# A change to a kernel

A Trainium2 kernel in raw Bass. Each change is traced through the code before it is run; then its result is given, and at the end why.

## The inputs

From the reference program:

~~~python
kernel_name = 'mk_early_fusion_d1_tok_img768_r4_755968'
~~~

The reference program's inputs, by name, type and shape:

~~~text
x: float32 [32, 64, 64, 3]
txt: float32 [32, 32, 192]
L0_tok_W: float32 [768, 192]
L0_tok_b: float32 [192]
L0_tok_pos_emb: float32 [16, 192]
L0_attn_Wq: float32 [192, 192]
L0_attn_bq: float32 [192]
L0_attn_Wk: float32 [192, 192]
L0_attn_bk: float32 [192]
L0_attn_Wv: float32 [192, 192]
L0_attn_bv: float32 [192]
L0_attn_Wo: float32 [192, 192]
L0_attn_bo: float32 [192]
L0_ffn_gate_w: float32 [8, 192]
L0_ffn_w13: float32 [8, 1024, 192]
L0_ffn_w2: float32 [8, 192, 512]
L0_ffn_norm_w: float32 [8, 192]
~~~

## The kernel

This version passes the check below. Parts that the changes do not touch are left out, as marked.

~~~python
from contextlib import ExitStack
import numpy as np
import concourse.bass as bass
from concourse import mybir
F32 = mybir.dt.float32
BF16 = mybir.dt.bfloat16
U32 = mybir.dt.uint32
ALU = mybir.AluOpType
ACT = mybir.ActivationFunctionType
AX = mybir.AxisListType
P = 128
B, IMG, PATCH, CH = 32, 64, 16, 3
NPATCH = (IMG // PATCH) ** 2
# ... lines 14 to 16 left out
S = NPATCH + NTXT
D = 192
D0, D1 = P, D - P
HEADS, HD = 12, 16
HG = HEADS // 4
NT = B // 2
HALF = 64
N = B * S
E, H = 8, 512
# ... lines 26 to 33 stand in the diff
assert CAP == 480 and N == 1536
def shape_constants():
    c = {}
    half = D // 2
    inv = (1.0 / np.float32(10000.0) ** (np.arange(half, dtype=np.float32) * np.float32(2.0) / np.float32(D))).astype(np.float32)
    ang = (np.arange(S, dtype=np.float32)[:, None] * inv[None, :]).astype(np.float32)
    cos, sin = np.cos(ang), np.sin(ang)
# ... lines 41 to 44 left out
    causal = np.where(np.tril(np.ones((S, S), bool)), 0.0, -1.0e30).astype(np.float32)
    for lo in (0, HALF):
        for j, scale in ((0, HD ** -0.5), (1, 1.0)):
            rope[lo:lo + S, 0, j] = cos2 * scale
            rope[lo:lo + S, 1, j] = sin2 * scale
        mask[lo:lo + S] = causal
    c["rope"] = rope.reshape(P, -1)
# ... lines 52 to 80 stand in the diff
    fused = nc.dram_tensor("patch_tokens", (B * NPATCH, D), F32, kind="Internal").ap()
    with ExitStack() as ctx:
        def sb(name, shape, dt=F32):
            return ctx.enter_context(nc.sbuf_tensor(name, shape, dt))
        def sem(name):
            return ctx.enter_context(nc.semaphore(name))
        ident_sb = sb("ident_sb", [P, P])
        rope_sb = sb("rope_sb", [P, 2, 2 * D])
        mask_sb = sb("mask_sb", [P, HEADS, S])
        small_sb = sb("small_sb", [P, SMALL])
        orderf_sb = sb("orderf_sb", [P, 2 * P])
        order_sb = sb("order_sb", [P, 2 * P], BF16)
# ... lines 93 to 99 left out
        wo0_sb = sb("wo0_sb", [P, D])
        wo1_sb = sb("wo1_sb", [D1 + 1, D])
        gate_sb = sb("gate_sb", [P, 2, E])
        zero_sb = sb("zero_sb", [P, SPP, ROW])
        h_all = sb("h_all", [P, NT, D])
# ... lines 105 to 117 left out
        mx = sb("mx", [P, HEADS])
        pr = sb("pr", [P, HEADS, 64])
        pT = sb("pT", [P, 2, HEADS // 2, P])
        rden = sb("rden", [P, HEADS])
        att = sb("att", [P, D])
        oT0 = sb("oT0", [P, P])
        oT1 = sb("oT1", [D1 + 1, P])
        st2 = sb("st2", [P, 6])
        mv2 = sb("mv2", [P, 2])
# ... lines 127 to 158 stand in the diff
        nw0_sb = sb("nw0_sb", [P, E])
        nw1_sb = sb("nw1_sb", [D1, E])
        zs = sb("zs", [CR, 2, CC, ROW])
        zn = sb("zn", [CR, CC, D])
        z0 = sb("z0", [P, 2, CAP])
        z1 = sb("z1", [D1, 2, CAP])
        sg = sb("sg", [P, 2, CAP])
        hT = sb("hT", [P, MH, CAP])
        yx = sb("yx", [CR, CC, D])
        yw = sb("yw", [CR, CC, D])
        tok = sb("tok", [CR, 2, CC], U32)
        bank = [ctx.enter_context(nc.psum_tensor(f"bank{i}", [P, 512], F32)) for i in range(8)]
        s_patch = sem("patch_in"); s_tokw = sem("tokw_in"); s_posb = sem("posb_in")
        s_const = sem("const_in"); s_wqkv = sem("wqkv_in"); s_wo = sem("wo_in")
        s_txt = sem("txt_in"); s_slots0 = sem("slots_cleared"); s_ptok_out = sem("patch_tokens_out")
        s_ptok_in = sem("patch_tokens_in"); s_h_out = sem("h_out")
        s_zero = sem("zero_ready"); s_gaps = sem("gaps_ready"); s_ones = sem("ones_ready")
        s_pe_tok = sem("patch_product"); s_posum = sem("pos_bias_sum"); s_ptok = sem("patch_tokens_ready")
        s_order = sem("order_bf16"); s_stat = sem("stats_ready"); s_rstd1 = sem("rstd1_ready")
        s_pre = sem("vector_pre_step")
        s_xn = sem("xn_ready"); s_xt = sem("xn_turned"); s_xT = sem("xT_ready")
        s_qkv = sem("qkv_product"); s_rope = sem("rope_parts"); s_qk = sem("qk_ready")
        s_v = sem("v_ready"); s_qkt = sem("qk_turned"); s_qkT = sem("qkT_ready")
        sA = sem("vector_step_A")
        s_sc = sem("scores"); s_sh = sem("scores_shifted"); s_exp = sem("exp_ready")
        s_pt = sem("probs_turned"); s_pT = sem("pT_ready"); sB = sem("vector_step_B")
        s_scread = sem("scores_read")
# ... lines 186 to 196 stand in the diff
        s_up = sem("up_product"); s_silu = sem("silu_ready"); s_hT = sem("hidden_ready")
        s_down = sem("down_product"); s_yx = sem("y_plus_x"); s_yw = sem("y_weighted")
# ... lines 199 to 211 stand in the diff
            sp.dma_start(tokw_sb[:, :, :], tokw).then_inc(s_tokw, 16)
            sp.dma_start(patch_sb[:, 3:6, :], patches[:, 3:6, :]).then_inc(s_patch, 16)
            sp.dma_start(posb_sb[:, :], posb).then_inc(s_posb, 16)
            sp.dma_start(tokb_sb[:, :], tokb).then_inc(s_posb, 16)
            sp.dma_start(ident_sb[:, :], ident).then_inc(s_const, 16)
            sp.wait_ge(s_gaps, 1)
            tx = txt.rearrange("(t two) s d -> two s t d", two=2)
            for two in range(2):
                at = two * HALF + NPATCH
                sp.dma_start(h_all[at:at + NTXT, :, :], tx[two]).then_inc(s_txt, 16)
            sp.dma_start(rope_sb[:, :, :], rope.rearrange("p (a b) -> p a b", a=2)).then_inc(s_const, 16)
            sp.dma_start(mask_sb[:, :, :], mask.rearrange("p (a b) -> p a b", a=HEADS)).then_inc(s_const, 16)
            sp.dma_start(small_sb[:, :], small).then_inc(s_const, 16)
            sp.dma_start(orderf_sb[:, :], order).then_inc(s_const, 16)
            sp.dma_start(wqkv0_sb[:, :], wqkv[0:P, :]).then_inc(s_wqkv, 16)
            sp.dma_start(wqkv1_sb[:, :], wqkv[P:D + 1, :]).then_inc(s_wqkv, 16)
            sp.dma_start(wo0_sb[:, :], wo[0:P, :]).then_inc(s_wo, 16)
# ... lines 229 to 237 left out
            sp.wait_ge(s_zero, 1)
            sp.dma_start(slots.rearrange("(p r) c -> p r c", p=P), zero_sb[:, :, :]).then_inc(s_slots0, 16)
            sp.dma_start(out[N:N + CAP, :].rearrange("(c p) d -> p c d", p=CR),
                         zero_sb[0:CR, 0:CC, 0:D]).then_inc(s_h_out, 16)
            sp.dma_start(nw0_sb[:, :], normw[0:P, :]).then_inc(s_nw, 16)
            sp.dma_start(nw1_sb[:, :], normw[P:D, :]).then_inc(s_nw, 16)
            def load_weights(e, par):
                sp.dma_start(w13a_sb[:, par, :], w13[bass.ds(e * D, P), :]).then_inc(s_w[par], 16)
                sp.dma_start(w13b_sb[:, par, :], w13[bass.ds(e * D + P, D1), :]).then_inc(s_w[par], 16)
                sp.dma_start(w2_sb[:, par, :, :],
                             w2[bass.ds(e * H, H), :].rearrange("(m p) d -> p m d", p=P)).then_inc(s_w[par], 16)
            def load_slots(e, par):
                sp.dma_start(zs[:, par, :, :],
                             slots[bass.ds(e * CAP, CAP), :].rearrange("(c p) r -> p c r", p=CR)).then_inc(s_zs[par], 16)
            load_weights(0, 0)
            load_weights(1, 1)
            sp.wait_ge(s_x2, NT)
# ... lines 255 to 262 stand in the diff
                for par in range(2):
                    e = pair * 2
                    sp.wait_ge(s_down, 2 * (e + (par - 1)))
                    load_weights(e + par, par)
                    sp.wait_ge(s_yw, CC * (e + (par - 1)))
                    sp.wait_ge(s_tok, e + (par - 1))
                    load_slots(e + par, par)
        @block.tensor
        def _(pe):
# ... lines 272 to 278 left out
            pe.wait_ge(s_const, 16 * 5)
            pe.wait_ge(s_wqkv, 32)
# ... lines 281 to 287 stand in the diff
                        pe.wait_ge(s_rope, i)
                    pe.transpose(bank[4][:, 0:P], xn[:, 0:D0], ident_sb[:, :])
                    pe.transpose(bank[4][0:D1, P:2 * P], xn[:, D0:D], ident_sb[:, :]).then_inc(s_xt, 1)
                if b:
                    pe.wait_ge(s_qkT, 2 * i)
                    if i0 >= 2:
                        pe.wait_ge(s_pT, 2 * (i - 1))
                    q = 1 - par
                    for j in range(4):
                        for g in range(HG):
                            for lo in (0, HALF):
                                mm = pe.matmul(bank[j][lo:lo + HALF, g * S:(g + 1) * S],
                                               qkT[32 * j:32 * j + HD, q, 0, g, lo:lo + HALF],
                                               qkT[32 * j:32 * j + HD, q, 1, g, lo:lo + S],
                                               start=True, stop=True)
                    mm.then_inc(s_sc, 1)
                if c:
# ... lines 305 to 311 stand in the diff
                            w = 2 * (HD + 1)
                            mm = pe.matmul(bank[6][lo:lo + HALF, p * w:(p + 1) * w],
                                           pT[:, par, p, lo:lo + HALF],
# ... lines 315 to 326 stand in the diff
                    x1 = xT1[:, :, :, :].rearrange("p a b c -> p (a b c)")
                    pe.matmul(bank[4][:, 0:2 * D], x0[:, HALF:3 * HALF], wqkv0_sb[:, 0:2 * D], start=True, stop=False)
                    pe.matmul(bank[4][:, 0:2 * D], x1[:, HALF:3 * HALF], wqkv1_sb[:, 0:2 * D], start=False, stop=True)
                    if i0 >= 1:
                        pe.wait_ge(s_v, 4 * i)
                    for two in range(2):
                        o = bank[5][:, two * D:(two + 1) * D]
# ... lines 334 to 347 stand in the diff
                        mm = pe.transpose(bank[p // 3][:, (p % 3) * P:(p % 3 + 1) * P],
                                          pr[:, 2 * p:2 * p + 2, :].rearrange("p a b -> p (a b)"), ident_sb[:, :])
# ... lines 350 to 362 stand in the diff
                        pe.wait_ge(s_scread, i)
                    for r in range(2):
                        for g in range(HG):
# ... lines 366 to 371 stand in the diff
                for c in range(CC):
                    pe.transpose(bank[4][:, c * CR:(c + 1) * CR], zn[:, c, 0:D0], ident_sb[0:CR, 0:CR])
                    mm = pe.transpose(bank[5][0:D1, c * CR:(c + 1) * CR], zn[:, c, D0:D], ident_sb[0:CR, 0:CR])
# ... lines 375 to 402 left out
            with pe.Fori(1, E // 2 - 1) as pair:
                expert(pair * 2, 2, 0, True)
                expert(pair * 2 + 1, 3, 1, True)
            expert(E - 2, E - 2, 0, True)
            expert(E - 1, E - 1, 1, False)
# ... lines 408 to 414 stand in the diff
                        act.wait_ge(s_qkv, i)
                    for n, xT, at in ((P, xT0, 0), (D1, xT1, P)):
                        turned = bank[4][0:n, at:at + P].rearrange("p (a c) -> p a c", a=2)
# ... lines 418 to 442 stand in the diff
                        act.wait_ge(s_pt, 2 * (i - 1))
                    act.activation(pr[:, :, 0:S].rearrange("p (g j) k -> p j g k", j=4),
                                   sm[:, :].rearrange("p (j g k) -> p j g k", j=4, g=HG), ACT.Exp).then_inc(s_exp, 1)
                if a:
                    act.wait_ge(s_qkv, i + 1)
                    if i0 >= 2:
                        act.wait_ge(s_pv, i - 1)
                    for two in range(2):
                        for odd in range(2):
                            lo = odd * HALF
                            act.copy(vbd[lo:lo + HALF, par, two, :, odd, 0:HD],
                                     bank[5][lo:lo + HALF, two * D:(two + 1) * D].rearrange(
                                         "p (a b d) -> p a b d", b=2, d=HD)[:, :, odd, :]).then_inc(s_v, 1)
                if b:
                    for r in range(2):
                        act.wait_ge(s_pt, 2 * (i - 1) + r + 1)
                        if r == 0 and i0 >= 3:
                            act.wait_ge(s_pv, i - 2)
# ... lines 461 to 470 stand in the diff
                        if r == 0 and (i0 >= 2):
                            act.wait_ge(s_sc, i - 1)
                        act.copy(qkT[:, par, r, :, :].rearrange("p a b -> p (a b)"),
                                 bank[2 + r][:, 0:3 * P]).then_inc(s_qkT, 1)
            pipeline(act, iteration)
            def prepare(e, e0, par):
# ... lines 477 to 480 left out
                act.mul(z0[:, par, :], bank[4][:, 0:CAP], nw0_sb[:, bass.ds(idx, 1)]).then_inc(s_z, 1)
                act.mul(z1[:, par, :], bank[5][0:D1, 0:CAP], nw1_sb[:, bass.ds(idx, 1)]).then_inc(s_z, 1)
            def expert(e, e0, par, more):
                for m in range(MH):
# ... lines 485 to 487 left out
                    act.activation(sg[:, m % 2, :], bank[2 * (m % 2)][:, 0:CAP], ACT.Silu).then_inc(s_silu, 1)
                if more:
                    prepare(e + 1, e0 + 1, 1 - par)
                for c in range(CC):
# ... lines 492 to 498 stand in the diff
            expert(1, 1, 1, True)
            with act.Fori(1, E // 2 - 1) as pair:
# ... lines 501 to 505 left out
        def _(dve):
            dve.memset(zero_sb[:, :, :], 0.0).then_inc(s_pre, 1)
            dve.wait_ge(s_pre, 1)
            dve.memset(xT1[D1:D1 + 1, :, :, :], 1.0)
            dve.memset(oT1[D1:D1 + 1, :], 1.0)
# ... lines 511 to 517 stand in the diff
            dve.memset(vbd[HALF:P, :, :, :, 1, HD:HD + 1], 1.0).then_inc(s_ones, 1)
            dve.wait_ge(s_posb, 32)
            dve.tensor_tensor(posb_sb[:, :], posb_sb[:, :], tokb_sb[:, :], ALU.add).then_inc(s_posum, 1)
            dve.wait_ge(s_posum, 1)
            for g in range(4):
                dve.wait_ge(s_pe_tok, g + 1)
                dve.tensor_tensor(ptok_sb[:, g, :], bank[g][:, 0:D], posb_sb[:, :], ALU.add).then_inc(s_ptok, 1)
            dve.wait_ge(s_const, 16 * 5)
            dve.tensor_copy(zero_sb[:, :, ID_COL], small_sb[:, SPARE0:SPARE0 + SPP]).then_inc(s_zero, 1)
            dve.tensor_copy(order_sb[:, :], orderf_sb[:, :]).then_inc(s_order, 1)
# ... lines 528 to 538 left out
            dve.tensor_scalar(ve1[:, :], mv[:, :, 1], LN_EPS, None, ALU.add).then_inc(s_stat, 1)
            dve.wait_ge(s_rstd1, 1)
            def norm1(t, t0):
                if t0 >= 1:
                    dve.wait_ge(s_xt, t)
                dve.tensor_scalar(xn[:, :], h_all[:, bass.ds(t, 1), :].rearrange("p a d -> p (a d)"),
                                  mv[:, bass.ds(t, 1), 0], rstd1[:, bass.ds(t, 1)],
                                  ALU.subtract, ALU.mult).then_inc(s_xn, 1)
            def steps(sem_, name, t):
                k = [0]
                def link(ins, wait=True):
                    k[0] += 1
                    ins.then_inc(sem_, 1)
                    if wait:
                        dve.wait_ge(sem_, STEPS[name] * t + k[0])
                def done():
# ... lines 555 to 563 stand in the diff
                    for j in range(4):
                        ins = dve.tensor_tensor(sm[:, j * HG * S:(j + 1) * HG * S], bank[j][:, 0:HG * S],
                                                mask_sb[:, 0:HG, :].rearrange("p a b -> p (a b)"), ALU.add)
                        if j == 3:
# ... lines 568 to 587 stand in the diff
                        dve.wait_ge(s_qk, i)
                    q2 = bank[4][:, 0:2 * D]
                    dve.tensor_tensor(rc[:, :], q2, rope_sb[:, 0, :], ALU.mult)
                    pairs = q2.rearrange("p (n two) -> p n two", two=2)
                    rs2 = rs[:, :].rearrange("p (n two) -> p n two", two=2)
# ... lines 593 to 663 stand in the diff
                if e0 >= 1:
# ... lines 665 to 667 left out
                dve.tensor_copy(tok[:, par, :], zs[:, par, :, ID_COL]).then_inc(s_tok, 1)
                for c in range(CC):
                    dve.tensor_scalar(zn[:, c, :], zs[:, par, c, 0:D], zs[:, par, c, RMS_COL:RMS_COL + 1],
                                      None, ALU.mult).then_inc(s_zn, 1)
            def expert(e, e0, par, more):
                if more:
                    scale(e + 1, e0 + 1, 1 - par)
                for m in range(MH):
# ... lines 676 to 678 left out
                    dve.tensor_tensor(hT[:, m, :], sg[:, m % 2, :], bank[2 * (m % 2) + 1][:, 0:CAP],
                                      ALU.mult).then_inc(s_hT, 1)
                for r in range(2):
# ... lines 682 to 684 left out
                    dve.tensor_tensor(yx[:, 2 * r:2 * r + 2, :],
                                      bank[6 + r][0:CR, 0:2 * D].rearrange("p (a d) -> p a d", a=2),
                                      zs[:, par, 2 * r:2 * r + 2, 0:D], ALU.add).then_inc(s_yx, 1)
# ... lines 688 to 696 left out
        def _(pool):
            pool.memset(h_all[32:64, :, :], 0.0)
            pool.memset(h_all[96:P, :, :], 0.0).then_inc(s_gaps, 1)
            pool.wait_ge(s_const, 16 * 5)
# ... lines 701 to 720 stand in the diff
                        pool.wait_ge(s_qkt, 2 * i)
# ... lines 722 to 743 stand in the diff
                pool.wait_ge(s_tok, e + 1)
                if e >= 1:
                    pool.wait_ge(s_add, 64 * e)
                for c in range(CC):
                    pool.wait_ge(s_yw, CC * e + c + 1)
                    pool.indirect_dma_start(
                        out=out, out_offset=bass.IndirectOffsetOnAxis(ap=tok[:, e % 2, c:c + 1], axis=0),
                        in_=yw[:, c, :], in_offset=None,
                        bounds_check=N + CAP - 1, oob_is_err=True, compute_op=ALU.add).then_inc(s_add, 16)
# ... lines 753 to 755 left out
def kernel(x, txt, L0_tok_W, L0_tok_b, L0_tok_pos_emb, L0_attn_Wq, L0_attn_bq, L0_attn_Wk, L0_attn_bk,
# ... lines 757 to 763 left out
    arrays = {
        "patches": flat.transpose(1, 0, 2),
        "txt": a["txt"],
        "posb": np.tile(a["L0_tok_pos_emb"], (P // NPATCH, 1)),
        "tokb": np.tile(a["L0_tok_b"][None, :], (P, 1)),
# ... lines 769 to 789 left out
~~~

## The check

Each version is built for the chip and then run in the instruction-level simulator with its race detector on. The run must end, and the outputs must be finite and agree with the reference within bounds. A version can fail by a data race, a semaphore race, a deadlock, NaN or inf, wrong values, a read of memory that it has not written, or a refusal by the build. The simulator fills memory that was never written with NaN and refuses most reads of bytes that still belong to an earlier tile.

## Change 1, to the kernel above

~~~diff
--- before.py
+++ after.py
@@ -26,8 +26,8 @@
 MH = H // P
 CAP = -(-5 * 2 * N // (4 * E))
 CC, CR = 4, CAP // 4
-ROW = D + 4
-W_COL, ID_COL, RMS_COL = D, D + 1, D + 2
+ROW = D + E + 2
+W_COL, ID_COL, RMS_COL = D, D + E, D + E + 1
 SPP = E * CAP // P
 FAR = 1.0e5
 LN_EPS, RMS_EPS = 1e-5, 1e-6
@@ -52,29 +52,28 @@
     c["mask"] = np.tile(mask, (1, HEADS))
     live = np.zeros(P, bool)
     live[:S] = live[HALF:HALF + S] = True
-    rev = np.tile(np.arange(E, 0, -1, dtype=np.float32), (P, 1))
+    experts = np.tile(np.arange(E, dtype=np.float32), (P, 1))
     gap = np.where(live, 0.0, FAR).astype(np.float32)[:, None]
     ids = np.full((P, NT), FAR, np.float32)
     for t in range(NT):
         ids[0:S, t] = (2 * t) * S + np.arange(S)
         ids[HALF:HALF + S, t] = (2 * t + 1) * S + np.arange(S)
     power = np.full((P, NT), -0.5, np.float32)
-    power = np.concatenate([power, np.full((P, 1), RMS_EPS, np.float32), np.full((P, 2), 2.0, np.float32)], axis=1)
+    power = np.concatenate([power, np.full((P, 2), RMS_EPS / 4, np.float32)], axis=1)
     spare = (N + np.arange(E * CAP) % CAP).reshape(P, SPP).astype(np.float32)
-    c["small"] = np.concatenate([rev, gap, power, ids, spare], axis=1)
+    c["small"] = np.concatenate([experts, gap, power, ids, spare], axis=1)
     before = (np.arange(P)[:, None] < np.arange(P)[None, :]) & live[:, None]
     every = np.repeat(live[:, None], P, axis=1)
     c["order"] = np.concatenate([before, every], axis=1).astype(np.float32)
     c["ident"] = np.eye(P, dtype=np.float32)
     return c
-REV0, GAP0, POW0 = 0, E, E + 1
+EXP0, GAP0, POW0 = 0, E, E + 1
 EPS0 = POW0 + NT
-TWO0 = EPS0 + 1
-IDS0 = TWO0 + 2
+IDS0 = EPS0 + 2
 SPARE0 = IDS0 + NT
 SMALL = SPARE0 + SPP
 PEEL = 6
-STEPS = {"B": 1, "C": 4, "D": 22}
+STEPS = {"B": 1, "C": 1, "R1": 3, "R2": 8}
 def build(nc, patches, txt, posb, tokb, tokw, wqkv, wo, gate, w13, w2, normw,
           rope, mask, small, order, ident, out):
     slots = nc.dram_tensor("slots", (E * CAP, ROW), F32, kind="Internal").ap()
@@ -127,32 +126,30 @@
         ve2 = sb("ve2", [P, 1])
         rstd2 = sb("rstd2", [P, 1])
         x2 = sb("x2", [P, 2, D])
+        rows = sb("rows", [P, 4, ROW])
         x2T0 = sb("x2T0", [P, P])
         x2T1 = sb("x2T1", [D1, P])
         squares = sb("squares", [P, D])
-        ssq = sb("ssq", [P, 1])
-        ms = sb("ms", [P, 1])
-        rms = sb("rms", [P, 1])
+        ssq = sb("ssq", [P, 2])
+        ms = sb("ms", [P, 2])
         lg = sb("lg", [P, E])
-        lg2 = sb("lg2", [P, E])
-        top = sb("top", [P, 2])
-        cand = sb("cand", [P, 2, E])
-        rank = sb("rank", [P, 2])
-        hot = sb("hot", [P, 2, E])
-        hots = sb("hots", [P, E], BF16)
-        pos = sb("pos", [P, E])
+        top = sb("top", [P, 2, E])
+        choice = sb("choice", [P, 2, E], U32)
+        chosen = sb("chosen", [P, 4])
+        hot = sb("hot", [P, 2, 2, E])
+        hots = sb("hots", [P, 2, E], BF16)
         count = sb("count", [P, E])
-        posk = sb("posk", [P, 2, E])
-        pk = sb("pk", [P, 2])
-        base = sb("base", [P, 2])
-        over = sb("over", [P, 2])
-        keep = sb("keep", [P, 2])
-        gapd = sb("gapd", [P, 1])
-        ratio = sb("ratio", [P, 1])
-        total = sb("total", [P, 1])
-        wts = sb("wts", [P, 2])
-        slot = sb("slot", [P, 2, 2], U32)
-        row = sb("row", [P, 2, 2, ROW])
+        pos = sb("pos", [P, 2, E])
+        posk = sb("posk", [P, 2, 2, E])
+        pk = sb("pk", [P, 4])
+        base = sb("base", [P, 4])
+        over = sb("over", [P, 4])
+        gapd = sb("gapd", [P, 2])
+        ratio = sb("ratio", [P, 2])
+        total = sb("total", [P, 2])
+        wts = sb("wts", [P, 2, 2])
+        wk = sb("wk", [P, 2, 2, E])
+        slot = sb("slot", [P, 4], U32)
         w13a_sb = sb("w13a_sb", [P, 2, 2 * H])
         w13b_sb = sb("w13b_sb", [D1, 2, 2 * H])
         w2_sb = sb("w2_sb", [P, 2, MH, D])
@@ -186,11 +183,14 @@
         s_pv = sem("values_product"); s_att = sem("attention_ready"); s_ot = sem("attention_turned")
         s_oT = sem("oT_ready"); s_proj = sem("projection"); s_var2 = sem("variance2_ready")
         s_rstd2 = sem("rstd2_ready"); s_x2 = sem("x2_ready"); sC = sem("vector_step_C")
+        s_res = sem("residual_added"); s_st2 = sem("statistics2"); s_mv2 = sem("mean_variance2")
         s_x2t = sem("x2_turned"); s_x2T = sem("x2T_ready"); s_ssq = sem("square_sum")
         s_ms = sem("mean_square"); s_rms = sem("rms_ready"); s_gate = sem("logits")
-        s_diff = sem("logit_gap"); s_ratio = sem("ratio_ready"); s_hots = sem("hots_ready")
-        s_pos = sem("positions"); s_slot = sem("slot_ready"); s_rowx = sem("row_x_ready"); s_rowid = sem("row_index_ready")
-        s_disp = [sem("dispatched_even"), sem("dispatched_odd")]; sD = sem("vector_step_D")
+        s_lg = sem("logits_copied"); s_top = sem("logits_sorted"); s_choice = sem("choice_ready")
+        s_chosen = sem("chosen_ready"); s_diff = sem("logit_gap"); s_ratio = sem("ratio_ready")
+        s_hots = sem("hots_ready"); s_pos = sem("positions"); s_slot = sem("slot_ready")
+        s_disp = sem("dispatched"); sR1 = sem("vector_step_R1")
+        sR2 = sem("vector_step_R2"); s_rowx = sem("row_x_ready")
         s_w = [sem("expert_weights_even"), sem("expert_weights_odd")]; s_nw = sem("norm_w_in")
         s_zs = [sem("slots_in_even"), sem("slots_in_odd")]
         s_zn = sem("z_scaled"); s_zt = sem("z_turned"); s_z = sem("z_ready")
@@ -199,13 +199,16 @@
         s_tok = sem("token_index"); s_add = sem("added")
         block = ctx.enter_context(nc.Block())
         def pipeline(eng, iteration):
+            def stages(i):
+                return ([0 <= i - k < NT for k in range(5)]
+                        + [i % 2 == 1 and 5 <= i <= NT + 3, i % 2 == 0 and 6 <= i <= NT + 4])
             for i in range(PEEL):
-                iteration(i, i, i % 2, *[i >= k for k in range(4)])
-            with eng.Fori(PEEL // 2, NT // 2 - 1) as turn:
-                iteration(turn * 2, PEEL, 0, True, True, True, True)
-                iteration(turn * 2 + 1, PEEL, 1, True, True, True, True)
-            for i in range(NT - 2, NT + 3):
-                iteration(i, i, i % 2, *[i - k < NT for k in range(4)])
+                iteration(i, i // 2, i, i % 4, *stages(i))
+            with eng.Fori(PEEL // 4, NT // 4 - 1) as turn:
+                for k in range(PEEL, PEEL + 4):
+                    iteration(turn * 4 + (k - 4), turn * 2 + (k // 2 - 2), PEEL, k % 4, *stages(k))
+            for i in range(NT - 2, NT + 5):
+                iteration(i, i // 2, i, i % 4, *stages(i))
         @block.sync
         def _(sp):
             sp.dma_start(patch_sb[:, 0:3, :], patches[:, 0:3, :]).then_inc(s_patch, 16)
@@ -255,8 +258,7 @@
             ho = out[0:N, :].rearrange("(b s) d -> b s d", s=S).rearrange("(t two) s d -> two s t d", two=2)
             for two in range(2):
                 sp.dma_start(ho[two], h_all[two * HALF:two * HALF + S, :, :]).then_inc(s_h_out, 16)
-            for par in range(2):
-                sp.wait_ge(s_disp[par], 32 * NT // 2)
+            sp.wait_ge(s_disp, 32 * NT)
             load_slots(0, 0)
             load_slots(1, 1)
             with sp.Fori(1, E // 2) as pair:
@@ -281,7 +283,8 @@
             pe.wait_ge(s_wo, 64)
             pe.wait_ge(s_ones, 1)
             pe.wait_ge(s_ptok, 4)
-            def iteration(i, i0, par, a, b, c, d):
+            def iteration(i, half, i0, quad, a, b, c, d, m, r1, r2):
+                par = quad % 2
                 if a:
                     pe.wait_ge(s_xn, i + 1)
                     if i0 >= 1:
@@ -305,7 +308,7 @@
                     pe.wait_ge(s_pT, 2 * (i - 1))
                     pe.wait_ge(s_v, 4 * (i - 1))
                     if i0 >= 3:
-                        pe.wait_ge(s_x2, i - 2)
+                        pe.wait_ge(s_res, i - 2)
                     for p in range(HEADS // 2):
                         for two in range(2):
                             lo = two * HALF
@@ -315,12 +318,6 @@
                                            vbd[:, par, two, p, :, :].rearrange("p a b -> p (a b)"),
                                            start=True, stop=True)
                     mm.then_inc(s_pv, 1)
-                if d:
-                    pe.wait_ge(s_x2, i - 2)
-                    if i0 >= 4:
-                        pe.wait_ge(s_slot, i - 3)
-                    pe.transpose(bank[7][:, 0:P], x2[:, 1 - par, 0:D0], ident_sb[:, :])
-                    pe.transpose(bank[7][0:D1, P:2 * P], x2[:, 1 - par, D0:D], ident_sb[:, :]).then_inc(s_x2t, 1)
                 if a:
                     pe.wait_ge(s_xT, i + 1)
                     x0 = xT0[:, :, :, :].rearrange("p a b c -> p (a b c)")
@@ -334,14 +331,24 @@
                         pe.matmul(o, x0[:, two * P:(two + 1) * P], wqkv0_sb[:, 2 * D:3 * D], start=True, stop=False)
                         mm = pe.matmul(o, x1[:, two * P:(two + 1) * P], wqkv1_sb[:, 2 * D:3 * D], start=False, stop=True)
                     mm.then_inc(s_qkv, 1)
-                if c:
-                    pe.wait_ge(s_att, i - 1)
-                    pe.transpose(bank[6][:, 0:P], att[:, 0:D0], ident_sb[:, :])
-                    pe.transpose(bank[6][0:D1, P:2 * P], att[:, D0:D], ident_sb[:, :]).then_inc(s_ot, 1)
+                if r1:
+                    pe.wait_ge(s_hots, half - 1)
+                    pe.wait_ge(s_lg, i - 3)
+                    p0 = 2 * P
+                    pe.matmul(bank[7][:, p0:p0 + E], order_sb[:, 0:P], hots[:, 0, :], start=True, stop=True)
+                    pe.matmul(bank[7][:, p0 + E:p0 + 2 * E], order_sb[:, 0:P], hots[:, 1, :], start=True, stop=False)
+                    pe.matmul(bank[7][:, p0 + E:p0 + 2 * E], order_sb[:, P:2 * P], hots[:, 0, :], start=False, stop=True)
+                    pe.matmul(bank[7][:, p0 + 2 * E:p0 + 3 * E], order_sb[:, P:2 * P], hots[:, 0, :], start=True, stop=False)
+                    pe.matmul(bank[7][:, p0 + 2 * E:p0 + 3 * E], order_sb[:, P:2 * P], hots[:, 1, :],
+                              start=False, stop=True).then_inc(s_pos, 1)
                 if d:
-                    pe.wait_ge(s_x2T, i - 2)
-                    pe.matmul(bank[7][:, 0:E], x2T0[:, :], gate_sb[:, 0, :], start=True, stop=False)
-                    pe.matmul(bank[7][:, 0:E], x2T1[:, :], gate_sb[0:D1, 1, :], start=False, stop=True).then_inc(s_gate, 1)
+                    pe.wait_ge(s_x2, i - 2)
+                    if i0 >= 4:
+                        pe.wait_ge(s_lg, i - 3)
+                    if i0 >= 6 and not par:
+                        pe.wait_ge(sR2, STEPS["R2"] * (half - 3) + 2)
+                    pe.transpose(bank[7][:, 0:P], x2[:, 1 - par, 0:D0], ident_sb[:, :])
+                    pe.transpose(bank[7][0:D1, P:2 * P], x2[:, 1 - par, D0:D], ident_sb[:, :]).then_inc(s_x2t, 1)
                 if b:
                     pe.wait_ge(s_exp, i)
                     for p in range(HEADS // 2):
@@ -350,13 +357,9 @@
                         if p % 3 == 2:
                             mm.then_inc(s_pt, 1)
                 if c:
-                    pe.wait_ge(s_oT, i - 1)
-                    pe.matmul(bank[6][:, 0:D], oT0[:, :], wo0_sb[:, :], start=True, stop=False)
-                    pe.matmul(bank[6][:, 0:D], oT1[:, :], wo1_sb[:, :], start=False, stop=True).then_inc(s_proj, 1)
-                if d:
-                    pe.wait_ge(s_hots, i - 2)
-                    pe.matmul(bank[7][:, 0:E], order_sb[:, 0:P], hots[:, :], start=True, stop=True)
-                    pe.matmul(bank[7][:, E:2 * E], order_sb[:, P:2 * P], hots[:, :], start=True, stop=True).then_inc(s_pos, 1)
+                    pe.wait_ge(s_att, i - 1)
+                    pe.transpose(bank[6][:, 0:P], att[:, 0:D0], ident_sb[:, :])
+                    pe.transpose(bank[6][0:D1, P:2 * P], att[:, D0:D], ident_sb[:, :]).then_inc(s_ot, 1)
                 if a:
                     pe.wait_ge(s_qk, i + 1)
                     if b:
@@ -366,6 +369,14 @@
                             mm = pe.transpose(bank[2 + r][:, g * P:(g + 1) * P],
                                               qk[:, r, 4 * g:4 * g + 4, :].rearrange("p a b -> p (a b)"), ident_sb[:, :])
                         mm.then_inc(s_qkt, 1)
+                if d:
+                    pe.wait_ge(s_x2T, i - 2)
+                    pe.matmul(bank[7][:, 0:E], x2T0[:, :], gate_sb[:, 0, :], start=True, stop=False)
+                    pe.matmul(bank[7][:, 0:E], x2T1[:, :], gate_sb[0:D1, 1, :], start=False, stop=True).then_inc(s_gate, 1)
+                if c:
+                    pe.wait_ge(s_oT, i - 1)
+                    pe.matmul(bank[6][:, 0:D], oT0[:, :], wo0_sb[:, :], start=True, stop=False)
+                    pe.matmul(bank[6][:, 0:D], oT1[:, :], wo1_sb[:, :], start=False, stop=True).then_inc(s_proj, 1)
             pipeline(pe, iteration)
             def turn(e, par):
                 pe.wait_ge(s_zn, CC * (e + 1))
@@ -408,7 +419,8 @@
         @block.scalar
         def _(act):
             act.wait_ge(s_ones, 1)
-            def iteration(i, i0, par, a, b, c, d):
+            def iteration(i, half, i0, quad, a, b, c, d, m, r1, r2):
+                par = quad % 2
                 if a:
                     act.wait_ge(s_xt, i + 1)
                     if i0 >= 1:
@@ -418,25 +430,20 @@
                         ins = act.copy(xT[0:n, :, :, :], turned.unsqueeze(2).to_broadcast([n, 2, 2, HALF]))
                     ins.then_inc(s_xT, 1)
                 if d:
-                    act.wait_ge(s_x2t, i - 2)
-                    if i0 >= 4:
-                        act.wait_ge(s_gate, i - 3)
-                    act.copy(x2T0[:, :], bank[7][:, 0:P])
-                    act.copy(x2T1[:, :], bank[7][0:D1, P:2 * P]).then_inc(s_x2T, 1)
-                    if i0 >= 4:
-                        act.wait_ge(s_ms, i - 3)
-                    act.activation(squares[:, :], x2[:, 1 - par, :], ACT.Square, scale=2.0 * D ** -0.5,
-                                   accum_out=ssq[:, :]).then_inc(s_ssq, 1)
+                    act.wait_ge(s_x2, i - 2)
                     if i0 >= 5:
-                        act.wait_ge(s_disp[1 - par], 16 * (i - 3 - (1 - par)))
-                    act.copy(row[:, 1 - par, :, 0:D],
-                             x2[:, 1 - par, :].unsqueeze(1).to_broadcast([P, 2, D])).then_inc(s_rowx, 1)
-                if c:
-                    act.wait_ge(s_ot, i - 1)
-                    if i0 >= 3:
-                        act.wait_ge(s_proj, i - 2)
-                    act.copy(oT0[:, :], bank[6][:, 0:P])
-                    act.copy(oT1[0:D1, :], bank[6][0:D1, P:2 * P]).then_inc(s_oT, 1)
+                        act.wait_ge(s_ms, i - 4)
+                    act.activation(squares[:, :], x2[:, 1 - par, :], ACT.Square, scale=D ** -0.5,
+                                   accum_out=ssq[:, 1 - par:2 - par]).then_inc(s_ssq, 1)
+                    if i0 >= 6:
+                        act.wait_ge(s_disp, 32 * (i - 6))
+                    act.copy(rows[:, (quad + 1) % 4, 0:D],
+                             x2[:, 1 - par, :]).then_inc(s_rowx, 1)
+                if r1:
+                    act.wait_ge(s_diff, half - 1)
+                    if i0 >= 6:
+                        act.wait_ge(sR2, STEPS["R2"] * (half - 2))
+                    act.activation(ratio[:, :], gapd[:, :], ACT.Exp).then_inc(s_ratio, 1)
                 if b:
                     act.wait_ge(s_sh, i)
                     if i0 >= 2:
@@ -461,10 +468,17 @@
                         act.copy(pT[:, 1 - par, 3 * r:3 * r + 3, :].rearrange("p a b -> p (a b)"),
                                  bank[r][:, 0:3 * P]).then_inc(s_pT, 1)
                 if d:
-                    act.wait_ge(s_diff, i - 2)
+                    act.wait_ge(s_x2t, i - 2)
                     if i0 >= 4:
-                        act.wait_ge(s_slot, i - 3)
-                    act.activation(ratio[:, :], gapd[:, :], ACT.Exp).then_inc(s_ratio, 1)
+                        act.wait_ge(s_gate, i - 3)
+                    act.copy(x2T0[:, :], bank[7][:, 0:P])
+                    act.copy(x2T1[:, :], bank[7][0:D1, P:2 * P]).then_inc(s_x2T, 1)
+                if c:
+                    act.wait_ge(s_ot, i - 1)
+                    if i0 >= 3:
+                        act.wait_ge(s_proj, i - 2)
+                    act.copy(oT0[:, :], bank[6][:, 0:P])
+                    act.copy(oT1[0:D1, :], bank[6][0:D1, P:2 * P]).then_inc(s_oT, 1)
                 if a:
                     for r in range(2):
                         act.wait_ge(s_qkt, 2 * i + r + 1)
@@ -492,7 +506,7 @@
                     act.wait_ge(s_yx, 2 * e + c // 2 + 1)
                     if e0 >= 1 and c == 0:
                         act.wait_ge(s_add, 64 * e)
-                    act.mul(yw[:, c, :], yx[:, c, :], zs[:, par, c, W_COL:W_COL + 1]).then_inc(s_yw, 1)
+                    act.mul(yw[:, c, :], yx[:, c, :], zs[:, par, c, bass.ds(e + W_COL, 1)]).then_inc(s_yw, 1)
             act.wait_ge(s_nw, 32)
             prepare(0, 0, 0)
             expert(0, 0, 0, True)
@@ -511,7 +525,6 @@
             dve.memset(qk[:, :, :, :], 0.0)
             dve.memset(pr[:, :, :], 0.0)
             dve.memset(count[:, :], 0.0)
-            dve.memset(row[:, :, :, ROW - 1:ROW], 0.0)
             dve.memset(vbd[:, :, :, :, :, :], 0.0).then_inc(s_pre, 1)
             dve.wait_ge(s_pre, 2)
             dve.memset(vbd[0:HALF, :, :, :, 0, HD:HD + 1], 1.0)
@@ -555,9 +568,68 @@
                     assert k[0] == STEPS[name], (name, k[0])
                 return link, done
             norm1(0, 0)
-            def iteration(i, i0, par, a, b, c, d):
+            def iteration(i, half, i0, quad, a, b, c, d, m, r1, r2):
+                par = quad % 2
+                if d:
+                    dve.wait_ge(s_rstd2, i - 2)
+                    if i0 >= 5:
+                        dve.wait_ge(s_rowx, i - 4)
+                        dve.wait_ge(s_x2t, i - 4)
+                    dve.tensor_scalar(x2[:, 1 - par, :], h_all[:, bass.ds(i - 3, 1), :].rearrange("p a d -> p (a d)"),
+                                      mv2[:, 0:1], rstd2[:, :], ALU.subtract, ALU.mult).then_inc(s_x2, 1)
+                if m:
+                    q = par
+                    dve.wait_ge(s_gate, i - 3)
+                    dve.tensor_copy(lg[:, :], bank[7][:, 0:E]).then_inc(s_lg, 1)
+                    dve.wait_ge(s_ones, 1)
+                    dve.wait_ge(s_lg, i - 3)
+                    dve.max(top[:, q, :], lg[:, :]).then_inc(s_top, 1)
+                    dve.wait_ge(s_ones, 1)
+                    dve.wait_ge(s_top, i - 3)
+                    dve.max_index(choice[:, q, :], top[:, q, :], lg[:, :]).then_inc(s_choice, 1)
+                    dve.wait_ge(s_choice, i - 3)
+                    dve.tensor_copy(chosen[:, 2 * q:2 * q + 2], choice[:, q, 0:2]).then_inc(s_chosen, 1)
+                    if r1:
+                        dve.wait_ge(s_chosen, i - 3)
+                if r1:
+                    link, done = steps(sR1, "R1", half - 2)
+                    dve.tensor_tensor(gapd[:, :], top[:, :, 1], top[:, :, 0], ALU.subtract).then_inc(s_diff, 1)
+                    ex = small_sb[:, EXP0:EXP0 + E].unsqueeze(1).to_broadcast([P, 4, E])
+                    link(dve.tensor_tensor(hot[:, :, :, :].rearrange("p a b e -> p (a b) e"), ex,
+                                           chosen[:, :].unsqueeze(2).to_broadcast([P, 4, E]), ALU.is_equal))
+                    dve.tensor_tensor(hots[:, :, :], hot[:, :, 0, :], hot[:, :, 1, :], ALU.add).then_inc(s_hots, 1)
+                    link(dve.tensor_scalar(base[:, :], chosen[:, :], float(CAP), small_sb[:, GAP0:GAP0 + 1],
+                                           ALU.mult, ALU.add), wait=False)
+                    link(dve.tensor_copy(over[:, :], chosen[:, :]), wait=False)
+                    done()
+                if r2:
+                    link, done = steps(sR2, "R2", half - 3)
+                    dve.wait_ge(s_pos, half - 2)
+                    p0 = 2 * P
+                    link(dve.tensor_tensor(pos[:, :, :], bank[7][:, p0:p0 + 2 * E].rearrange("p (a e) -> p a e", a=2),
+                                           count[:, :].unsqueeze(1).to_broadcast([P, 2, E]), ALU.add))
+                    link(dve.tensor_tensor(count[:, :], bank[7][:, p0 + 2 * E:p0 + 3 * E], count[:, :], ALU.add), wait=False)
+                    dve.tensor_tensor(posk[:, :, :, :], hot[:, :, :, :],
+                                      pos[:, :, :].unsqueeze(2).to_broadcast([P, 2, 2, E]), ALU.mult)
+                    dve.wait_ge(s_ratio, half - 2)
+                    link(dve.tensor_scalar(total[:, :], ratio[:, :], 1.0, None, ALU.add))
+                    link(dve.tensor_reduce(pk[:, :], posk[:, :, :, :].rearrange("p a b e -> p (a b) e"), AX.X, ALU.add),
+                         wait=False)
+                    link(dve.reciprocal(wts[:, :, 0], total[:, :]))
+                    link(dve.tensor_tensor(base[:, :], base[:, :], pk[:, :], ALU.add), wait=False)
+                    dve.tensor_tensor(wts[:, :, 1], wts[:, :, 0], ratio[:, :], ALU.mult)
+                    link(dve.tensor_scalar(over[:, :], pk[:, :], float(CAP), FAR, ALU.is_ge, ALU.mult))
+                    if i0 >= 6:
+                        dve.wait_ge(s_disp, 64 * (half - 3))
+                    dve.tensor_tensor(slot[:, :],
+                                      over[:, :], base[:, :], ALU.add)
+                    link(dve.tensor_tensor(wk[:, :, :, :], hot[:, :, :, :],
+                                           wts[:, :, :].unsqueeze(3).to_broadcast([P, 2, 2, E]), ALU.mult))
+                    dve.tensor_tensor(rows[:, (quad + 2) % 4:(quad + 2) % 4 + 2, W_COL:W_COL + E], wk[:, :, 0, :], wk[:, :, 1, :],
+                                      ALU.add).then_inc(s_slot, 1)
+                    done()
                 if b:
-                    linkb, doneb = steps(sB, "B", i - 1)
+                    link, done = steps(sB, "B", i - 1)
                     dve.wait_ge(s_sc, i)
                     if i0 >= 2:
                         dve.wait_ge(s_exp, i - 1)
@@ -568,20 +640,10 @@
                             ins.then_inc(s_scread, 1)
                     dve.wait_ge(s_scread, i)
                     sm3 = sm[:, :].rearrange("p (h k) -> p h k", k=S)
-                    linkb(dve.tensor_reduce(mx[:, :], sm3, AX.X, ALU.max))
+                    link(dve.tensor_reduce(mx[:, :], sm3, AX.X, ALU.max))
                     dve.tensor_tensor(sm3, sm3, mx[:, :].unsqueeze(2).to_broadcast([P, HEADS, S]),
                                       ALU.subtract).then_inc(s_sh, 1)
-                    doneb()
-                if c:
-                    link, done = steps(sC, "C", i - 2)
-                    dve.wait_ge(s_pv, i - 1)
-                    o4 = bank[6][:, 0:HEADS * (HD + 1)].rearrange("p (h d) -> p h d", h=HEADS)
-                    link(dve.reciprocal(rden[:, :], o4[:, :, HD]))
-                    if i0 >= 3:
-                        dve.wait_ge(s_ot, i - 2)
-                    dve.tensor_tensor(att[:, :].rearrange("p (h d) -> p h d", h=HEADS), o4[:, :, 0:HD],
-                                      rden[:, :].unsqueeze(2).to_broadcast([P, HEADS, HD]),
-                                      ALU.mult).then_inc(s_att, 1)
+                    done()
                 if a:
                     dve.wait_ge(s_qkv, i + 1)
                     if i0 >= 1:
@@ -593,71 +655,33 @@
                     sn2 = rope_sb[:, 1, :].rearrange("p (n two) -> p n two", two=2)
                     dve.tensor_tensor(rs2[:, :, 0], pairs[:, :, 1], sn2[:, :, 0], ALU.mult)
                     dve.tensor_tensor(rs2[:, :, 1], pairs[:, :, 0], sn2[:, :, 1], ALU.mult).then_inc(s_rope, 1)
-                rev = small_sb[:, REV0:REV0 + E]
+                if c:
+                    link, done = steps(sC, "C", i - 2)
+                    dve.wait_ge(s_pv, i - 1)
+                    o4 = bank[6][:, 0:HEADS * (HD + 1)].rearrange("p (h d) -> p h d", h=HEADS)
+                    link(dve.reciprocal(rden[:, :], o4[:, :, HD]))
+                    if i0 >= 3:
+                        dve.wait_ge(s_ot, i - 2)
+                    dve.tensor_tensor(att[:, :].rearrange("p (h d) -> p h d", h=HEADS), o4[:, :, 0:HD],
+                                      rden[:, :].unsqueeze(2).to_broadcast([P, HEADS, HD]),
+                                      ALU.mult).then_inc(s_att, 1)
+                if a and i0 + 1 < NT:
+                    norm1(i + 1, i0 + 1)
                 if c:
                     dve.wait_ge(s_proj, i - 1)
                     ht = h_all[:, bass.ds(i - 2, 1), :].rearrange("p a d -> p (a d)")
-                    link(dve.tensor_tensor(ht, bank[6][:, 0:D], ht, ALU.add))
-                if a and i0 + 1 < NT:
-                    norm1(i + 1, i0 + 1)
-                if c:
-                    link(dve.bn_stats(st2[:, :], ht))
-                if d:
-                    linkd, doned = steps(sD, "D", i - 3)
-                    dve.wait_ge(s_gate, i - 2)
-                    linkd(dve.tensor_copy(lg[:, :], bank[7][:, 0:E]), wait=False)
-                if c:
-                    link(dve.bn_aggr(mv2[:, :], st2[:, :]))
+                    dve.tensor_tensor(ht, bank[6][:, 0:D], ht, ALU.add).then_inc(s_res, 1)
+                    dve.wait_ge(s_ones, 1)
+                    dve.wait_ge(s_res, i - 1)
+                    dve.bn_stats(st2[:, :], ht).then_inc(s_st2, 1)
+                    dve.wait_ge(s_ones, 1)
+                    dve.wait_ge(s_st2, i - 1)
+                    dve.bn_aggr(mv2[:, :], st2[:, :]).then_inc(s_mv2, 1)
+                    dve.wait_ge(s_mv2, i - 1)
                     if i0 >= 3:
                         dve.wait_ge(s_rstd2, i - 2)
                     dve.tensor_scalar(ve2[:, :], mv2[:, 1:2], LN_EPS, None, ALU.add).then_inc(s_var2, 1)
                     done()
-                if d:
-                    t = i - 3
-                    dve.wait_ge(sD, STEPS["D"] * t + 1)
-                    linkd(dve.tensor_reduce(top[:, 0:1], lg[:, :], AX.X, ALU.max))
-                    linkd(dve.scalar_tensor_tensor(cand[:, 0, :], lg[:, :], top[:, 0:1], rev, ALU.is_ge, ALU.mult))
-                    linkd(dve.tensor_reduce(rank[:, 0:1], cand[:, 0, :], AX.X, ALU.max))
-                    linkd(dve.tensor_scalar(hot[:, 0, :], rev, rank[:, 0:1], None, ALU.is_equal))
-                    linkd(dve.scalar_tensor_tensor(lg2[:, :], hot[:, 0, :], -1.0e30, lg[:, :], ALU.mult, ALU.add))
-                    linkd(dve.tensor_reduce(top[:, 1:2], lg2[:, :], AX.X, ALU.max))
-                    if i0 >= 4:
-                        dve.wait_ge(s_ratio, i - 3)
-                    dve.tensor_tensor(gapd[:, :], top[:, 1:2], top[:, 0:1], ALU.subtract).then_inc(s_diff, 1)
-                    linkd(dve.scalar_tensor_tensor(cand[:, 1, :], lg2[:, :], top[:, 1:2], rev, ALU.is_ge, ALU.mult))
-                    linkd(dve.tensor_reduce(rank[:, 1:2], cand[:, 1, :], AX.X, ALU.max))
-                    linkd(dve.tensor_scalar(hot[:, 1, :], rev, rank[:, 1:2], None, ALU.is_equal))
-                    dve.tensor_tensor(hots[:, :], hot[:, 0, :], hot[:, 1, :], ALU.add).then_inc(s_hots, 1)
-                    linkd(dve.tensor_scalar(base[:, :], rank[:, :], -float(CAP), float(CAP * E), ALU.mult, ALU.add))
-                    dve.wait_ge(s_ratio, i - 2)
-                    linkd(dve.tensor_scalar(total[:, :], ratio[:, :], 1.0, None, ALU.add))
-                    linkd(dve.reciprocal(wts[:, 0:1], total[:, :]))
-                    linkd(dve.tensor_tensor(wts[:, 1:2], wts[:, 0:1], ratio[:, :], ALU.mult))
-                if c:
-                    dve.wait_ge(s_rstd2, i - 1)
-                    if i0 >= 4:
-                        dve.wait_ge(s_rowx, i - 3)
-                        dve.wait_ge(s_x2t, i - 3)
-                        dve.wait_ge(s_ssq, i - 3)
-                    dve.tensor_scalar(x2[:, par, :], ht, mv2[:, 0:1], rstd2[:, :], ALU.subtract,
-                                      ALU.mult).then_inc(s_x2, 1)
-                if d:
-                    dve.wait_ge(s_pos, i - 2)
-                    linkd(dve.tensor_tensor(pos[:, :], bank[7][:, 0:E], count[:, :], ALU.add))
-                    linkd(dve.tensor_tensor(count[:, :], bank[7][:, E:2 * E], count[:, :], ALU.add))
-                    linkd(dve.tensor_tensor(posk[:, :, :], hot[:, :, :],
-                                            pos[:, :].unsqueeze(1).to_broadcast([P, 2, E]), ALU.mult))
-                    linkd(dve.tensor_reduce(pk[:, :], posk[:, :, :], AX.X, ALU.add))
-                    linkd(dve.tensor_scalar(over[:, :], pk[:, :], float(CAP), FAR, ALU.is_ge, ALU.mult))
-                    linkd(dve.tensor_scalar(keep[:, :], pk[:, :], float(CAP), None, ALU.is_lt))
-                    linkd(dve.tensor_tensor(base[:, :], base[:, :], pk[:, :], ALU.add))
-                    q = 1 - par
-                    if i0 >= 5:
-                        dve.wait_ge(s_disp[q], 16 * (t - q))
-                    linkd(dve.tensor_tensor(row[:, q, :, W_COL], wts[:, :], keep[:, :], ALU.mult))
-                    dve.scalar_tensor_tensor(slot[:, q, :], over[:, :], small_sb[:, GAP0:GAP0 + 1], base[:, :],
-                                             ALU.add, ALU.add).then_inc(s_slot, 1)
-                    doned()
             pipeline(dve, iteration)
             def scale(e, e0, par):
                 dve.wait_ge(s_zs[par], 8 * (e - par) + 16)
@@ -701,20 +725,21 @@
             pool.wait_ge(s_stat, 1)
             pool.tensor_tensor(rstd1[:, :], ve1[:, :], small_sb[:, POW0:POW0 + NT], ALU.pow).then_inc(s_rstd1, 1)
             pool.wait_ge(s_slots0, 16)
-            def iteration(i, i0, par, a, b, c, d):
-                t, q = i - 3, 1 - par
+            def iteration(i, half, i0, quad, a, b, c, d, m, r1, r2):
+                par = quad % 2
                 if d:
+                    q = 1 - par
                     pool.wait_ge(s_ssq, i - 2)
-                    pool.tensor_tensor(ms[:, :], ssq[:, :], small_sb[:, EPS0:EPS0 + 1], ALU.add).then_inc(s_ms, 1)
+                    pool.tensor_tensor(ms[:, q:q + 1], ssq[:, q:q + 1], small_sb[:, EPS0:EPS0 + 1],
+                                       ALU.add).then_inc(s_ms, 1)
                     pool.wait_ge(s_ms, i - 2)
-                    pool.tensor_tensor(rms[:, :], ms[:, :], small_sb[:, POW0:POW0 + 1], ALU.pow).then_inc(s_rms, 1)
-                    if i0 >= 5:
-                        pool.wait_ge(s_disp[q], 16 * (t - q))
-                    pool.wait_ge(s_rms, i - 2)
-                    pool.tensor_tensor(row[:, q, :, RMS_COL], rms[:, :].to_broadcast([P, 2]),
-                                       small_sb[:, TWO0:TWO0 + 2], ALU.mult)
-                    pool.tensor_copy(row[:, q, :, ID_COL],
-                                     small_sb[:, bass.ds(t + IDS0, 1)].to_broadcast([P, 2])).then_inc(s_rowid, 1)
+                    if i0 >= 6:
+                        pool.wait_ge(s_disp, 32 * (i - 6))
+                        pool.wait_ge(s_ms, i - 2)
+                    r = (quad + 1) % 4
+                    pool.tensor_copy(rows[:, r, ID_COL:ID_COL + 1], small_sb[:, bass.ds(i + (IDS0 - 3), 1)])
+                    pool.tensor_tensor(rows[:, r, RMS_COL:RMS_COL + 1], ms[:, q:q + 1],
+                                       small_sb[:, POW0:POW0 + 1], ALU.pow).then_inc(s_rms, 1)
                 if a:
                     pool.wait_ge(s_rope, i + 1)
                     if i0 >= 1:
@@ -722,22 +747,23 @@
                     pool.tensor_tensor(qk[:, :, :, 0:HD].rearrange("p a h d -> p (a h) d"),
                                        rc[:, :].rearrange("p (h d) -> p h d", d=HD),
                                        rs[:, :].rearrange("p (h d) -> p h d", d=HD), ALU.add).then_inc(s_qk, 1)
+                for t, q in ([(i - 6, par)] if i0 >= 6 else []) + ([(i - 5, 1)] if i0 == NT + 4 else []):
+                    pool.wait_ge(s_slot, half - 2)
+                    pool.wait_ge(s_ones, 1)
+                    pool.wait_ge(s_rms, t + 1)
+                    pool.wait_ge(s_rowx, t + 1)
+                    for k in range(2):
+                        pool.indirect_dma_start(
+                            out=slots, out_offset=bass.IndirectOffsetOnAxis(
+                                ap=slot[:, 2 * q + k:2 * q + k + 1], axis=0),
+                            in_=rows[:, (quad + 2 + (q - par)) % 4, :], in_offset=None,
+                            bounds_check=E * CAP - 1, oob_is_err=False).then_inc(s_disp, 16)
                 if c:
                     pool.wait_ge(s_var2, i - 1)
                     if i0 >= 3:
                         pool.wait_ge(s_x2, i - 2)
                     pool.tensor_tensor(rstd2[:, :], ve2[:, :], small_sb[:, POW0:POW0 + 1],
                                        ALU.pow).then_inc(s_rstd2, 1)
-                if d:
-                    pool.wait_ge(s_ones, 1)
-                    pool.wait_ge(s_rowid, i - 2)
-                    pool.wait_ge(s_rowx, i - 2)
-                    pool.wait_ge(s_slot, i - 2)
-                    for k in range(2):
-                        pool.indirect_dma_start(
-                            out=slots, out_offset=bass.IndirectOffsetOnAxis(ap=slot[:, q, k:k + 1], axis=0),
-                            in_=row[:, q, k, :], in_offset=None,
-                            bounds_check=E * CAP - 1, oob_is_err=False).then_inc(s_disp[q], 16)
             pipeline(pool, iteration)
             pool.wait_ge(s_h_out, 48)
             for e in range(E):
~~~

### Trace

1. The hunks in order:
- Constants: `ROW` 196 to 202, `W_COL` 192, `ID_COL` 200, `RMS_COL` 201.
- `small`: expert ids replace `rev`, eps becomes two columns, the 2.0 columns go. `STEPS` changes.
- Buffers: `rows[P,4,ROW]`, with paired `top`, `choice`, `chosen`, `hot`, `slot`. New semaphores, one `s_disp`.
- `pipeline`: four iterations per turn, seven stage flags.
- SP: one wait on `s_disp`.
- PE: stage order changes, `r1` matmuls go to bank 7 columns 256:280.
- ACT: `ssq`, `rows` and `ratio` move; the weight column becomes `e + W_COL`.
- DVE: `d`, `m`, `r1`, `r2` come first, `a` precedes `c`, the `row` memset goes.
- Pool: rms goes straight into `rows`, dispatch runs three iterations later.

2. Do the loops cover every iteration? Peeled i=0..5. `Fori(1, 3)` gives turn 1: i=6..9 and turn 2: 10..13, with half = 2·turn + (k//2−2) = 3,3,4,4 at turn 1, and quad = i%4. Tail 14..20. `r1` runs at 5,7,..,19 and `r2` at 6,8,..,20, eight each. Tile 15 passes `m` at 19. Complete.

3. Do columns and shapes agree? `small` is 8+1+16+2+16+30 = 73, and `SMALL` is 8+1+16+2+16+30. The old RMS was 2/sqrt(4·mean + 1e-6); the new is 1/sqrt(mean + 0.25e-6), identical. `i + (IDS0 - 3)` is tile i−3. `zero_sb` grows 720 bytes per partition, other growth is small, and the unseen allocations prevent a total.

4. Is each row slot right? ACT and Pool write `(quad + 1) % 4`, that is (i−3)%4. R2 at even i writes weights at `(quad + 2) % 4` and the next, tiles i−6 and i−5. Dispatch reads `(quad + 2 + (q - par)) % 4`; at i=20 the extra tile 15 gives slot 3. All agree. Weights, x, id and rms occupy disjoint columns, and `s_slot`, `s_rowx` and `s_rms` gate the read.

5. Can the shared `s_disp` pass early? The Trainium skill's DMA page warns that two in-flight DMAs on one semaphore can fill each other's count. At iteration i, tile i−7's row slot is reused and the wait is `32 * (i - 6)`, exactly tiles 0..i−7. Pool executes that wait in `d` before issuing tile i−6, so no later increment can stand in. At i=7: 32, tile 0 only. At i=18: 384. After `d` ends, i=19 issues tile 13 with tile 12 possibly in flight; the next wait is DVE's 64·7=448 at i=20, the whole sum, and tiles 14 and 15 need `s_slot` 8, incremented after it. SP waits 512, everything. The early-pass question closes by issue order plus full sums.

6. Are the routing steps ordered on DVE? `m` waits `s_lg`, `s_top`, `s_choice` between dependants; `r1` adds `s_chosen`. R1 links: hot, base, over = 3. R2 links: pos 1, count 2, total 3, pk 4, reciprocal 5, base 6, over 7, wk 8. `posk` has no increment, but total's wait stands behind it and the skill's PSUM page states the VectorE queue is strict FIFO. Reciprocal's wait likewise follows pk; over's wait follows base and `wts[:, :, 1]`; wk's wait precedes the row sum. Base from R1 is read after several waited R2 instructions. Counts match `STEPS`.

7. Are the cross-engine reuses covered? `gapd` is rewritten at i=7 after R2 at 6 waited `s_ratio` 1. `ratio` is rewritten at i=7 after `sR2` reaches 8. `hots` is rewritten after R2 waited `s_pos`. `ssq` column 1−par is rewritten at i=5 after `s_ms` 1. The dropped `s_ssq` wait before `x2`: `s_rowx` is incremented by a later ACT instruction, and the same FIFO statement covers the squares read. `x2` also waits `s_x2t`.

8. Can bank 7 collide? The skill forbids two engines on one bank and quadrant, whatever the columns. PE `r1` waits `s_hots`, which follows the preceding R2's bank reads, and `s_lg` i−3, after the logits copy. ACT's turned copies precede gate through `s_x2T`. At even i, R2 reads positions while PE could begin transposes; `pe.wait_ge(sR2, STEPS["R2"] * (half - 3) + 2)` holds them until pos and count finished: value 2 at i=6. Odd transposes wait `s_lg`. DVE's R2 reads follow `m`'s gate wait.

9. Do the `start=True` clears destroy sums? Each accumulating pair completes before the next begins, so clearing bits harms nothing; data in columns 256:280 remains through the transposes and gate. Tile 2t+1 gets before·hots1 + every·hots0 and count gets both totals, the right order of positions.

10. Does bank 6 still hold? Values wait `s_res` i−2, after DVE's last projection read; `s_att` and `s_oT` order the middle.

11. Is there a cycle? In iteration i, DVE `d`, `m`, `r1`, `r2` need only PE, ACT and Pool results from i−1. Then scores feed `b`, qkv feeds `a`, pv feeds `c`. PE needs `s_hots`, `s_exp`, `s_att`, `s_qk`, `s_x2T`, `s_oT` in turn; ACT gives exp, pT, x2T, oT in matching order. Pool's qk precedes dispatch, and its rstd2 waits x2 i−2, produced at the head of DVE's iteration. `x2` waits rstd2 from i−1. No cycle appears.

12. Are values and operands sound? `max` yields eight descending values from eight logits; U32 indices convert to fp32 ids. The softmax pair is 1/(1+r) and r/(1+r). Without `keep`, overflow still gets FAR in `slot`, beyond the bound, and is skipped. Dead rows carry FAR through GAP0 and the order matrix masks them. Expert e reads its own weight column. `chosen` is fully written by i=5 (i=4 and i=5). Pool touches SBUF only.

13. Weighed: no step found a fault. The riskiest access is R2's bank 7 read beside PE's next transposes, closed by the `sR2 ... + 2` wait; next is `s_disp`, closed by Pool's wait before each steady-state dispatch. A pass is forecast; the residue lies in builder acceptance of the new DVE forms.

Verdict before the run: it passes the check (chance of passing: 80 in 100).

### Result

The version passed the check.

## Why change 1 passed

A near version failed with a data race:

~~~text
PsumBankConflict: PSUM bank conflict (core 0): Activation READ(bank7) and the earlier PE WRITE(bank7) both use PSUM bank 7, partitions 0-31, and nothing orders them: the earlier instruction is PE instruction #327 and engine Activation is only synchronized with PE instructions through #322.
Prior Instruction I-582 :  PE Matmult out=[dt.float32@bank7_set+272:[[512, 128], [1, 8]]] in=[dt.bfloat16@hots_set+8:[[16, 128], [1, 8]], dt.bfloat16@order_sb_set+128:[[256, 128], [1, 128]]] start_tensor_calc=False stop_tensor_calc=True tile_size=(128, 128) tile_position=(0, 0)  update:S[positions]++1
[cut]
~~~

From that version to this one:

~~~diff
--- before.py
+++ after.py
@@ -332,4 +332,14 @@
                         mm = pe.matmul(o, x1[:, two * P:(two + 1) * P], wqkv1_sb[:, 2 * D:3 * D], start=False, stop=True)
                     mm.then_inc(s_qkv, 1)
+                if r1:
+                    pe.wait_ge(s_hots, half - 1)
+                    pe.wait_ge(s_lg, i - 3)
+                    p0 = 2 * P
+                    pe.matmul(bank[7][:, p0:p0 + E], order_sb[:, 0:P], hots[:, 0, :], start=True, stop=True)
+                    pe.matmul(bank[7][:, p0 + E:p0 + 2 * E], order_sb[:, 0:P], hots[:, 1, :], start=True, stop=False)
+                    pe.matmul(bank[7][:, p0 + E:p0 + 2 * E], order_sb[:, P:2 * P], hots[:, 0, :], start=False, stop=True)
+                    pe.matmul(bank[7][:, p0 + 2 * E:p0 + 3 * E], order_sb[:, P:2 * P], hots[:, 0, :], start=True, stop=False)
+                    pe.matmul(bank[7][:, p0 + 2 * E:p0 + 3 * E], order_sb[:, P:2 * P], hots[:, 1, :],
+                              start=False, stop=True).then_inc(s_pos, 1)
                 if d:
                     pe.wait_ge(s_x2, i - 2)
@@ -347,14 +357,4 @@
                         if p % 3 == 2:
                             mm.then_inc(s_pt, 1)
-                if r1:
-                    pe.wait_ge(s_hots, half - 1)
-                    pe.wait_ge(s_lg, i - 3)
-                    p0 = 2 * P
-                    pe.matmul(bank[7][:, p0:p0 + E], order_sb[:, 0:P], hots[:, 0, :], start=True, stop=True)
-                    pe.matmul(bank[7][:, p0 + E:p0 + 2 * E], order_sb[:, 0:P], hots[:, 1, :], start=True, stop=False)
-                    pe.matmul(bank[7][:, p0 + E:p0 + 2 * E], order_sb[:, P:2 * P], hots[:, 0, :], start=False, stop=True)
-                    pe.matmul(bank[7][:, p0 + 2 * E:p0 + 3 * E], order_sb[:, P:2 * P], hots[:, 0, :], start=True, stop=False)
-                    pe.matmul(bank[7][:, p0 + 2 * E:p0 + 3 * E], order_sb[:, P:2 * P], hots[:, 1, :],
-                              start=False, stop=True).then_inc(s_pos, 1)
                 if c:
                     pe.wait_ge(s_att, i - 1)
~~~

The easiest place to break is bank 7, which PE writes with transposes, logits and positions, and which ACT and DVE read. The rule, stated by the message and the Trainium skill's PSUM page, is that two engines may not touch one bank and quadrant unordered, whatever the columns.

In the near version the `if r1:` matmuls stood after the `d` transposes and the probability transposes. ACT's `act.copy(x2T0[:, :], bank[7][:, 0:P])` waits for `s_x2t` and, through `s_gate`, for the previous tile's logits, besides earlier waits such as `s_pt`. Nothing ordered it after the later position matmuls. The message names PE instruction #327, a matmul into bank 7 that increments `positions`, with Activation synchronized only through #322. The reader is likely one of the two turned copies, since ACT reads bank 7 nowhere else in the printed pipeline.

Here the same five matmuls precede the transpose that ends in `.then_inc(s_x2t, 1)`. The skill states that matmuls complete in program order, so `act.wait_ge(s_x2t, i - 2)` covers them. On the other side, `pe.wait_ge(s_lg, i - 3)` holds the matmuls until the previous logits are copied. Those logits followed `s_x2T`, hence ACT's previous copies. The last position matmuls at i=19 have no `d` stage beside them and so no ACT copy.

On a chip. No chip run of this version is shown, and a pass in the simulator leaves that open.

The trace in hindsight. The forecast was right. Step 8 decided it, and it closed only part of the risk. It orders the position matmuls against DVE through `s_hots`, `s_lg` and the `sR2` wait, and says "ACT's turned copies precede gate through `s_x2T`". It never asks what orders ACT's copies after the same iteration's position matmuls, which is the pair the near run broke. Their place before the `s_x2t` transposes closes it. Step 13 ranked the DVE read as riskiest. Step 3 left the space total to unseen allocations, and step 13 left acceptance of the DVE forms open; the result settles both for the build and simulator.

To carry over. When PE matmuls are moved within a stage that shares a PSUM bank, check for every reader of that bank whether the semaphore it waits on is incremented after the moved writes, or whether the moved writes wait for that reader, even where the columns are disjoint.
